# A change to a kernel

A Trainium2 kernel in raw Bass. Each change is traced through the code before it is run; then its result is given, and at the end why.

## The inputs

From the reference program:

~~~python
kernel_name = 'mk_early_fusion_embed_d2_tok_img512_r4_c29094'
~~~

The reference program's inputs, by name, type and shape:

~~~text
x: float32 [32, 3, 224, 224]
x_txt: int32 [32, 77]
L0_tok_conv_w: float32 [768, 128]
L0_tok_conv_b: float32 [128]
L0_tok_cls_token: float32 [1, 1, 128]
L0_tok_pos_embed: float32 [1, 197, 128]
L0_tok_ln1_w: float32 [4, 128]
L0_tok_ln1_b: float32 [4, 128]
L0_tok_qkv_w: float32 [4, 128, 384]
L0_tok_qkv_b: float32 [4, 384]
L0_tok_proj_w: float32 [4, 128, 128]
L0_tok_proj_b: float32 [4, 128]
L0_tok_ln2_w: float32 [4, 128]
L0_tok_ln2_b: float32 [4, 128]
L0_tok_fc1_w: float32 [4, 128, 256]
L0_tok_fc1_b: float32 [4, 256]
L0_tok_fc2_w: float32 [4, 256, 128]
L0_tok_fc2_b: float32 [4, 128]
L0_tok_norm_w: float32 [128]
L0_tok_norm_b: float32 [128]
L0_txt_word2sememe: float32 [8000, 512]
L0_txt_W: float32 [512, 128]
L0_attn_w_qkv: float32 [384, 128]
L0_attn_w_agg: float32 [128, 128]
L0_attn_b_agg: float32 [128]
L0_ffn_ln_in_g: float32 [128]
L0_ffn_ln_in_b: float32 [128]
L0_ffn_router_w: float32 [128, 16]
L0_ffn_router_b: float32 [16]
L0_ffn_ew1: float32 [16, 128, 512]
L0_ffn_eb1: float32 [16, 512]
L0_ffn_ew2: float32 [16, 512, 128]
L0_ffn_eb2: float32 [16, 128]
L0_ffn_sw1: float32 [128, 256]
L0_ffn_sb1: float32 [256]
L0_ffn_sw2: float32 [256, 128]
L0_ffn_sb2: float32 [128]
L0_ffn_ff_ln_g: float32 [128]
L0_ffn_ff_ln_b: float32 [128]
L0_ffn_ff_w1: float32 [128, 512]
L0_ffn_ff_b1: float32 [512]
L0_ffn_ff_w2: float32 [512, 128]
L0_ffn_ff_b2: float32 [128]
L1_attn_W_qkv: float32 [128, 384]
L1_attn_b_qkv: float32 [384]
L1_attn_W_out: float32 [128, 128]
L1_attn_b_out: float32 [128]
L1_attn_W_gate: float32 [128, 128]
L1_attn_b_gate: float32 [128]
L1_attn_pos_bias: float32 [43, 8]
L1_attn_scale_embed: float32 [43, 16]
L1_attn_if_gain: float32 [8]
L1_attn_disp_amp: float32 [8]
L1_ffn_Wg: float32 [128, 8]
L1_ffn_W1: float32 [8, 128, 256]
L1_ffn_b1: float32 [8, 256]
L1_ffn_W2: float32 [8, 256, 128]
L1_ffn_b2: float32 [8, 128]
~~~

## The kernel

This version passes the check below. Parts that the changes do not touch are left out, as marked.

~~~python
import math
from contextlib import ExitStack
import concourse.bass as bass
from concourse import mybir
F32 = mybir.dt.float32
BF16 = mybir.dt.bfloat16
I32 = mybir.dt.int32
ACT = mybir.ActivationFunctionType
ALU = mybir.AluOpType
AX = mybir.AxisListType
P = 128
BATCH = 32
HEADS, HD = 8, 16
SLOT = 32
EPS = 1e-5
RSQRT_MAGIC = float(0x5F3759DF)
class Semaphores:
    FIRST = 110
    def __init__(self, nc, ctx):
        self.nc, self.ctx, self.next = nc, ctx, self.FIRST
    def take(self, name):
        self.next += 1
        return self.ctx.enter_context(self.nc.semaphore(name, num=self.next - 1))
    def finish(self):
        self.nc.all_engine_barrier(sems_to_clear=range(self.FIRST, self.next))
class Geometry:
    def __init__(self, tokens):
        self.tokens = tokens
        self.tiles = -(-tokens // P)
        self.start = [t * P for t in range(self.tiles - 1)] + [tokens - P]
        self.own = [0] * (self.tiles - 1) + [P - (tokens - (self.tiles - 1) * P)]
def rsqrt(e, linked, v, y, s):
    linked(e.tensor_scalar(y.bitcast(I32), v.bitcast(I32), -0.5, RSQRT_MAGIC, ALU.mult, ALU.add))
    for _ in range(3):
        linked(e.tensor_tensor(s, y, y, ALU.mult))
        linked(e.scalar_tensor_tensor(s, s, -0.5, v, ALU.mult, ALU.mult))
        linked(e.scalar_tensor_tensor(y, s, 1.5, y, ALU.add, ALU.mult))
def chain(e, sig):
    count = [0]
    def linked(ins):
        count[0] += 1
# ... lines 42 to 48 stand in the diff
    N = layers * rounds
    mlp = "fc1" in w
    wide = nt * T <= 512
    jobs = [(h, list(range(nt))) for h in range(HEADS)] if wide else \
        [(h, [t]) for h in range(HEADS) for t in range(nt)]
    Jb = len(jobs)
    J = G * Jb
    JW = (nt if wide else 1) * T
    QUAD = len(jobs) // 2
    PV_LAG = 3
    SLOTS = 10 if wide else 20
    FIRST_S = 18 if wide else 26
    FC_GAP = 4 if mlp else 0
    PER = J + FC_GAP
    FIRST_ST = PER + (4 if wide else 14)
    LAST_STATS = FIRST_ST + J + PV_LAG + 10
    assert not mlp or 2 * PER + 14 > LAST_STATS
    def order_of():
        tick = {}
        def put(at, *ev):
            tick.setdefault(at, []).append(ev)
        for k in range(N):
            r = k * PER
            for g in range(G):
# ... lines 73 to 84 left out
                for j in range(g * Jb, (g + 1) * Jb):
                    put(r + FIRST_ST + j, "st", k, g, j)
                    if j % QUAD == QUAD - 1:
                        put(r + FIRST_ST + j + PV_LAG, "pv", k, g, j)
                end = r + FIRST_ST + (g + 1) * Jb + PV_LAG
                put(end - 1, "os", k, g, 0)
                put(end + 2, "o", k, g, 0)
                put(end + 5, "oT", k, g, 0)
                put(end + 8, "proj", k, g, 0)
                if mlp:
                    c = r + LAST_STATS
                    put(end + 10, "statsC", k, g, 0)
                    put(c + 4 + 3 * g, "z2", k, g, 0)
# ... lines 98 to 104 stand in the diff
            order += tick[t]
        return order
    order = order_of()
    two = 1 if wide else 2
    NGB = 3 if wide else 2
    needs = {"yT": 1, "qk": two, "v": 1, "m": 1, "o": two, "oT": 1, "proj": 1, "y2T": 1, "fc1": 1, "fc2": 1}
    use, uses = {}, 0
    for ev, k, g, _ in order:
        for i in range(needs.get(ev, 0)):
            use[ev, k, g, i] = (uses % NGB, uses // NGB)
# ... lines 115 to 117 left out
    with ExitStack() as ctx:
        sems = Semaphores(nc, ctx)
        def sb(name, shape, dt=F32):
            return ctx.enter_context(nc.sbuf_tensor(f"{tag}_{name}", shape, dt))
        def signal(name):
            return sems.take(f"{tag}_{name}")
        LW = min(layers, 2)
        Wqk = sb("Wqk", [P, LW, 2 * P])
        Wv = sb("Wv", [P, LW, P])
        bvm = sb("bvm", [P, LW, nt, P])
# ... lines 128 to 149 left out
        OS = sb("OS", [P, 2, T])
        RD = sb("RD", [P, 8 * nt])
        ON = sb("ON", [P, G, nt, P])
        OT = sb("OT", [P, G, nt, P])
        if mlp:
# ... lines 155 to 166 stand in the diff
        scr = nc.dram_tensor(f"{tag}_scr", (G, 2, 3, P, T), BF16).ap()
        gready = [signal(f"gready{i}") for i in range(NGB)]
        gfree = [signal(f"gfree{i}") for i in range(NGB)]
        z_ready = signal("z_ready")
# ... lines 171 to 191 left out
        h2_biased = signal("h2_biased")
        hid_ready = signal("hid_ready")
        rs_ready = signal("rs_ready")
        own = signal("own")
# ... lines 196 to 201 stand in the diff
                     (bvm[:, to, :, :], w["bvm"][l]), (colsA[:, to, :], w["cols"][l]),
                     (rowp[:, to, :], w["rows"][l:l + 1, 0, :].to_broadcast([P, P])), (Wp[:, to, :], w["proj"][l])]
            if mlp:
                loads += [(W1[:, to, :], w["fc1"][l]), (W2[:, to, :, :], w["fc2"][l].rearrange("(c a) b -> a c b", a=P)),
                          (rowf[:, to, :], w["rows"][l:l + 1, 1, :].to_broadcast([P, P]))]
            return loads
        NW = len(weight_loads(0))
        def weights_of(e, k, g):
            if k % rounds == 0 and g == 0:
                l = k // rounds
                e.wait_ge(weights_in[l % LW], 16 * NW * (l // LW + 1))
        def image(k, g):
            return H[:, k % rounds * G + g, :, :]
        def bank_of(e, key):
            b, n = use[key]
            if n > 0:
                e.wait_ge(gfree[b], n)
            return GB[b], gready[b]
        def filled(e, key):
            b, n = use[key]
            e.wait_ge(gready[b], n + 1)
            return GB[b], gfree[b]
        with nc.Block(no_gpsimd_drain=True) as block:
# ... lines 225 to 230 stand in the diff
                for ev, k, g, j in order:
                    l = k // rounds
                    u = k * G + g
                    if ev == "yT" and g == 0 and k % rounds == 4 and 2 <= l + 1 < layers:
                        b, n = use["fc2", l * rounds - 1, G - 1, 0]
                        e.wait_ge(gfree[b], n + 1)
# ... lines 237 to 242 stand in the diff
                            e.wait_ge(stacked[g], 96 * k)
                        e.dma_start(scr[g].rearrange("x p c t -> c x p t"), parts[:, g, :, :, :]).then_inc(spilled[g], 16)
                    if ev == "stack":
                        e.wait_ge(spilled[g], 16 * (k + 1))
# ... lines 247 to 253 left out
                                            scr[g, x, part:part + n, :, :]
                                            .rearrange("p (d h) t -> (p d) h t", h=HEADS)).then_inc(stacked[g], 16)
                    if ev == "m":
                        e.wait_ge(mT_ready, u + 1)
# ... lines 258 to 263 stand in the diff
                    lw, q, u = k // rounds % LW, k % 2, k * G + g
                    if ev in ("yT", "y2T"):
                        if ev == "yT":
                            weights_of(e, k, g)
# ... lines 268 to 272 left out
                        bank, done = bank_of(e, (ev, k, g, 0))
                        for t in range(nt):
                            mm = e.transpose(bank[:, geo.start[t]:geo.start[t] + P], z[:, t, :], ident[:, :])
                        mm.then_inc(done, 1)
                    if ev == "qk":
                        e.wait_ge(yT_ready, u + 1)
                        for x in range(2):
                            if x < two:
                                bank, done = bank_of(e, (ev, k, g, x))
# ... lines 282 to 284 left out
                            if x == 1 or not wide:
                                mm.then_inc(done, 1)
                    if ev == "v":
                        bank, done = bank_of(e, (ev, k, g, 0))
# ... lines 289 to 291 left out
                        mm.then_inc(done, 1)
# ... lines 293 to 316 left out
                    if ev == "m":
                        e.wait_ge(mp_ready, u + 1)
                        bank, done = bank_of(e, (ev, k, g, 0))
# ... lines 320 to 323 left out
                        mm.then_inc(done, 1)
# ... lines 325 to 339 left out
                    if ev == "o":
                        e.wait_ge(os_ready, u + 1)
                        for x in range(2):
                            if x < two:
                                bank, done = bank_of(e, (ev, k, g, x))
# ... lines 345 to 348 left out
                            if x == 1 or not wide:
                                mm.then_inc(done, 1)
                        e.wait_ge(done, use[ev, k, g, two - 1][1] + 1)
                        e.sem_inc(o_turned, 1)
                    if ev == "oT":
                        e.wait_ge(on_ready, u + 1)
                        bank, done = bank_of(e, (ev, k, g, 0))
                        for t in range(nt):
                            mm = e.transpose(bank[:, t * P:(t + 1) * P], ON[:, g, t, :], ident[:, :])
                        mm.then_inc(done, 1)
                    if ev == "proj":
                        e.wait_ge(oT_ready, u + 1)
                        bank, done = bank_of(e, (ev, k, g, 0))
# ... lines 362 to 364 left out
                        mm.then_inc(done, 1)
                    if ev == "fc1":
                        e.wait_ge(y2T_ready, u + 1)
                        bank, done = bank_of(e, (ev, k, g, 0))
# ... lines 369 to 371 left out
                        mm.then_inc(done, 1)
                    if ev == "fc2":
                        e.wait_ge(hid_ready, u + 1)
                        bank, done = bank_of(e, (ev, k, g, 0))
# ... lines 376 to 380 left out
                        mm.then_inc(done, 1)
            @block.scalar
            def _(e):
                def turned(k, g, ev, dst, wcol, bcol, ready):
                    bank, free = filled(e, (ev, k, g, 0))
                    cols = colsA[:, k // rounds % LW, :]
                    e.activation(dst, bank[:, 0:T], ACT.Identity, scale=cols[:, wcol:wcol + 1],
                                 bias=cols[:, bcol:bcol + 1]).then_inc(ready, 1)
                    e.wait_ge(ready, k * G + g + 1)
                    e.sem_inc(free, 1)
                e.wait_ge(prepared, 1)
                for ev, k, g, j in order:
                    lw, u = k // rounds % LW, k * G + g
                    if ev == "z":
                        e.wait_ge(rs_ready, k + 1)
# ... lines 396 to 401 stand in the diff
                    if ev == "y2T":
                        turned(k, g, ev, y2T[:, g, :], 4, 5, y2T_ready)
                    if ev == "qk":
                        if k > 0:
                            e.wait_ge(split2, 2 * (u - G + 1))
                        for x in range(2):
# ... lines 408 to 410 left out
                            a = e.activation(qk32[:, g, x, :], bank[:, at:at + T], ACT.Identity,
                                             bias=colsA[:, lw, x:x + 1])
# ... lines 413 to 415 left out
                        e.wait_ge(gfree[b], n + 1)
# ... lines 417 to 436 left out
                    if ev == "oT":
                        bank, free = filled(e, (ev, k, g, 0))
                        e.activation(OT[:, g, :, :].rearrange("p t c -> p (t c)"), bank[:, 0:nt * P],
                                     ACT.Identity).then_inc(oT_ready, 1)
                        e.wait_ge(oT_ready, u + 1)
                        e.sem_inc(free, 1)
                    if ev == "fc1":
                        bank, free = filled(e, (ev, k, g, 0))
                        for x in range(2):
                            a = e.activation(hid[:, g, x, :], bank[:, x * T:(x + 1) * T], ACT.Gelu,
                                             bias=colsA[:, lw, 6 + x:7 + x])
                        a.then_inc(free, 1)
                        b, n = use[ev, k, g, 0]
                        e.wait_ge(gfree[b], n + 1)
# ... lines 451 to 454 left out
            def _(e):
                for ev, k, g, j in order:
                    lw, u = k // rounds % LW, k * G + g
                    if ev == "qk":
                        weights_of(e, k, g)
                        e.wait_ge(qk_ready, u + 1)
                        if k > 0:
                            e.wait_ge(spilled[g], 16 * k)
                        for x in range(2):
                            e.tensor_copy(parts[:, g, x, 2 * x, :], qk32[:, g, x, :]).then_inc(split1, 1)
                        for x in range(2):
                            e.wait_ge(split1, 2 * u + 1 + x)
                            e.tensor_tensor(rest[:, g, x, :], qk32[:, g, x, :], parts[:, g, x, 2 * x, :],
                                            ALU.subtract).then_inc(split2, 1)
                        e.wait_ge(split2, 2 * u + 2)
                        e.tensor_copy(parts[:, g, :, 1, :], rest[:, g, :, :]).then_inc(split3, 1)
                        e.wait_ge(split3, u + 1)
# ... lines 472 to 477 stand in the diff
                    if ev == "y2T":
                        e.wait_ge(z2_ready, u + 1)
                        e.tensor_tensor(image(k, g), image(k, g), rowf[:, lw:lw + 1, :].to_broadcast([P, nt, P]),
                                        ALU.add).then_inc(h2_biased, 1)
            @block.vector
            def _(e):
                linked, links = chain(e, own)
                A, C = 0, G * nt
                def statistics(h, at, half):
                    for t in range(nt):
                        ins = e.bn_stats(st6[:, half * nt + t, :], h[:, t, :])
                    linked(ins)
                    for t in range(nt):
                        ins = e.bn_aggr(mv[:, at + t, :], st6[:, half * nt + t, :])
                    linked(ins)
# ... lines 493 to 499 stand in the diff
                                            mask[:, t:t + 1].unsqueeze(2).to_broadcast([P, G, HEADS]))
                ins.then_inc(prepared, 1)
                for ev, k, g, j in order:
# ... lines 503 to 513 stand in the diff
                            linked(e.tensor_scalar(var[:, n0:n1], mv[:, n0:n1, 1], EPS, None, ALU.add))
                            rsqrt(e, linked, var[:, n0:n1], rs[:, n0:n1], tmp[:, n0:n1])
                            e.scalar_tensor_tensor(nm[:, n0:n1], mv[:, n0:n1, 0], -1.0, rs[:, n0:n1],
                                                   ALU.mult, ALU.mult).then_inc(rs_ready, 1)
                    if ev == "z2":
                        if k > 0:
                            e.wait_ge(y2T_ready, u - G + 1)
                        for t in range(nt):
                            at = (G + g) * nt + t
                            ins = e.tensor_scalar(Z2[:, g, t, :], image(k, g)[:, t, :], mv[:, at, 0:1],
# ... lines 524 to 537 left out
                    if ev == "s":
# ... lines 539 to 544 left out
                        if j % Jb == Jb - 1:
# ... lines 546 to 549 left out
                            e.tensor_tensor(Mp[:, g, :, 2, :], Mr[:, g, :, :], Mp[:, g, :, 1, :],
                                            ALU.subtract).then_inc(mp_ready, 1)
# ... lines 552 to 563 left out
                    if ev == "o":
# ... lines 565 to 571 left out
                        for x in range(0 if wide else 2):
# ... lines 573 to 576 left out
                            e.tensor_tensor(
                                ON[:, g, :, x * 64:(x + 1) * 64].rearrange("p t (h d) -> p t h d", d=HD),
                                o4[:, :, :, 0:HD], rd.unsqueeze(3).to_broadcast([P, nt, 4, HD]),
                                ALU.mult).then_inc(free, 1)
                        b, n = use[ev, k, g, two - 1]
                        e.wait_ge(gfree[b], n + 1)
                        e.sem_inc(on_ready, 1)
                    if ev == "proj":
# ... lines 585 to 590 left out
                        e.wait_ge(gfree[b], n + 1)
                    if ev == "fc2":
                        e.wait_ge(h2_biased, u + 1)
                        bank, free = filled(e, (ev, k, g, 0))
                        e.tensor_tensor(image(k, g), bank[:, 0:nt * P].rearrange("p (t c) -> p t c", c=P),
                                        image(k, g), ALU.add).then_inc(free, 1)
        sems.finish()
def moe_phase(nc, tag, src, dst, cfg, w, ident):
    E, chunks, act, inner = cfg["experts"], cfg["chunks"], cfg["act"], cfg["inner"]
    S, F = cfg.get("shared", 0), cfg.get("ff_chunks", 0)
    HW = chunks * P
# ... lines 602 to 604 left out
    tokens = src.shape[0]
# ... lines 606 to 613 left out
    SG, GT, SC = 8, 4, 2
    NSG, NG = -(-NTI // SG), -(-NTI // GT)
    NSC = -(-NSG // SC)
    ZR, XR, YR, WR_, HR, RING, YGR, YTR = 3, 6, 4, 5, 2, 16, 3, 4
# ... lines 618 to 621 left out
    with ExitStack() as ctx:
        sems = Semaphores(nc, ctx)
        def sb(name, shape, dt=F32):
            return ctx.enter_context(nc.sbuf_tensor(f"{tag}_{name}", shape, dt))
        def signal(name):
            return sems.take(f"{tag}_{name}")
# ... lines 628 to 648 left out
        before = sb("before", [P, P])
# ... lines 650 to 667 left out
        moved = sb("moved", [P, SG, 2])
# ... lines 669 to 671 left out
        st6 = sb("st6", [P, SC * SG, 6])
        mv = sb("mv", [P, SC * SG, 2])
        var = sb("var", [P, SC * SG])
        rs = sb("rs", [P, SC * SG])
        tmp = sb("tmp", [P, SC * SG])
# ... lines 677 to 714 left out
        TB, GB, HB, YB = banks[0:2], banks[2:4], banks[4:6], banks[6:8]
        zs = nc.dram_tensor(f"{tag}_zs", (ROWS, P), F32).ap()
        ys = nc.dram_tensor(f"{tag}_ys", (NT * SW, P), F32).ap()
        x_in = [signal(f"x_in{i}") for i in range(NSC)]
# ... lines 719 to 721 left out
        own = signal("own")
# ... lines 723 to 763 left out
        out_ready = signal("out_ready")
        stored = signal("stored")
# ... lines 766 to 786 left out
        def pad(e, half):
            e.wait_ge(nrow_ready, 1)
            for x in range(half, E, 2):
                at = e.value_load(nrow[0:1, x:x + 1], min_val=0, max_val=E * CAP - SW)
                e.dma_start(zs[bass.ds(at, SW), :].rearrange("(b p) c -> p b c", p=P),
                            zeros[:, :].unsqueeze(1).to_broadcast([P, NB, P])).then_inc(padded, 16)
        with nc.Block() as block:
            @block.sync
            def _(e):
                for to, fr in x_loads[0]:
                    e.dma_start(to, fr).then_inc(x_in[0], 16)
                for to, fr in w_loads:
                    e.dma_start(to, fr).then_inc(w_in, 16)
                for i in range(1, NSC):
                    for to, fr in x_loads[i]:
                        e.dma_start(to, fr).then_inc(x_in[i], 16)
                for to, fr in we_loads:
                    e.dma_start(to, fr).then_inc(we_in, 16)
                e.wait_ge(set_up, 1)
                e.dma_start(zs[E * CAP:ROWS, :].rearrange("(k p) c -> p k c", p=P),
                            zeros[:, :].unsqueeze(1).to_broadcast([P, (E - 1) * NB, P])).then_inc(padded, 16)
# ... lines 808 to 811 left out
                def store(j):
# ... lines 813 to 826 left out
                for g in range(NG):
                    e.wait_ge(out_ready, g + 1)
# ... lines 829 to 836 left out
            def _(e):
# ... lines 838 to 1273 left out
                def finish(g):
                    nt, t0 = len(group_of[g]), group_of[g][0]
                    e.wait_ge(f_filled, g + 1)
                    e.tensor_tensor(X[:, t0:t0 + nt, :], YB[g % 2][:, 0:nt * P].rearrange("p (t c) -> p t c", c=P),
                                    X[:, t0:t0 + nt, :], ALU.add).then_inc(out_ready, 1)
# ... lines 1279 to 1312 left out
    rounds = [[(4 * r + 3 - x, 0) for x in range(4)] for r in range(len(near) // 4)]
    rounds.append([(o, far[0]) for o in reversed(far[0:3])] + [(far[3], far[3])])
    rounds.append([(o, o) for o in far[4:]])
    place = {o: (r // 4, x, r % 4) for r, four in enumerate(rounds) for x, (o, _) in enumerate(four)}
    return rounds, place
def dilated_phase(nc, tag, src, dst, w, ident):
    T = w["tokens"]
    geo = Geometry(T)
    nt = geo.tiles
    OFF = offsets_of(T)
    NO = len(OFF)
    NS, FOUR, B, LB = 3, 4, BATCH, 4
    PAD = OFF[-1]
    QUADS = -(-NO // FOUR)
    BBS, AVS, PRS, RING = 3, 5, 4, 3
    rounds, place = dilated_rounds(OFF)
    NR = len(rounds)
# ... lines 1330 to 1332 left out
    with ExitStack() as ctx:
        sems = Semaphores(nc, ctx)
        def sb(name, shape, dt=F32):
            return ctx.enter_context(nc.sbuf_tensor(f"{tag}_{name}", shape, dt))
        def signal(name):
            return sems.take(f"{tag}_{name}")
# ... lines 1339 to 1371 left out
        st6 = sb("st6", [P, nt, 6])
        mv = sb("mv", [P, 2, LB * nt, 2])
        var = sb("var", [P, LB * nt])
        rs = sb("rs", [P, LB * nt])
        tmp = sb("tmp", [P, LB * nt])
        banks = [ctx.enter_context(nc.psum_tensor(f"{tag}_ps{i}", [P, 512], F32)) for i in range(8)]
        SB, BB, AB, GB = banks[0:3], banks[3:6], banks[6], banks[7]
        x_in = [signal(f"x_in{b}") for b in range(B // LB)]
        loaded = signal("loaded")
        built = signal("built")
        own = signal("own")
# ... lines 1383 to 1404 left out
        out_ready = signal("out_ready")
        stored = signal("stored")
# ... lines 1407 to 1429 left out
        SC = [1 + 9 * r // 4 for r in range(NR)]
# ... lines 1431 to 1470 left out
        with nc.Block() as block:
            @block.sync
            def _(e):
                def batch(b):
                    for t in range(nt):
                        e.dma_start(X[:, b * LB:(b + 1) * LB, t, :],
                                    srcb[b * LB:(b + 1) * LB, geo.start[t]:geo.start[t] + P, :]
                                    .rearrange("b p c -> p b c")).then_inc(x_in[b], 16)
                batch(0)
                for to, fr in loads:
                    e.dma_start(to, fr).then_inc(loaded, 16)
                for b in range(1, B // LB):
                    batch(b)
                for g in range(B):
                    e.wait_ge(out_ready, g + 1)
                    e.dma_start(dstb[g, 0:(nt - 1) * P, :].rearrange("(t p) c -> p t c", p=P),
                                X[:, g, 0:nt - 1, :]).then_inc(stored, 16)
                    e.dma_start(dstb[g, (nt - 1) * P:T, :], X[geo.own[-1]:P, g, nt - 1, :]).then_inc(stored, 16)
                e.wait_ge(stored, 32 * B)
            @block.tensor
            def _(e):
# ... lines 1492 to 1506 left out
                for ev, g, i in pe_order:
# ... lines 1508 to 1519 left out
                    if ev == "sc":
# ... lines 1521 to 1529 left out
                        for x in sorted(range(len(rounds[i])), key=lambda x: -rounds[i][x][1]):
                            o, c = rounds[i][x]
                            s, gr, _ = place[o]
# ... lines 1533 to 1591 left out
            def _(e):
                e.wait_ge(loaded, 16 * len(loads))
                e.wait_ge(built, 2)
                for ev, g, i in act_order:
                    if ev == "yT":
                        e.wait_ge(g_filled, filled[ev, g, 0])
                        e.activation(yT[:, g % 2, :], GB[:, 0:T], ACT.Identity).then_inc(yT_ready, 1)
                    if ev == "qkv":
                        e.wait_ge(g_filled, filled[ev, g, i])
                        if i < 3:
                            to = (q[:, g % RING, :], kpad[:, g % RING, PAD:], vpad[:, g % RING, PAD:])[i]
                            e.activation(to, GB[:, 0:T], ACT.Identity, bias=cols[:, i:i + 1]).then_inc(qkv_ready, 1)
                        else:
                            e.activation(gt[:, g % RING, :], GB[:, 0:T], ACT.Tanh, scale=0.5,
                                         bias=cols[:, 5:6]).then_inc(qkv_ready, 1)
                            e.wait_ge(qkv_ready, 4 * (g + 1))
                            e.activation(gt[:, g % RING, :], gt[:, g % RING, :], ACT.Identity, scale=cols[:, 6:7],
                                         bias=cols[:, 6:7]).then_inc(gt_ready, 1)
                    if ev == "mT":
                        e.wait_ge(g_filled, filled[ev, g, 0])
                        e.activation(mT[0:HEADS, :], GB[0:HEADS, 0:T], ACT.Identity).then_inc(mT_ready, 1)
                    if ev == "spread":
# ... lines 1614 to 1616 left out
                        e.activation(R[:, g % 2, :], GB[:, 0:T], ACT.Identity).then_inc(r_copied, 1)
# ... lines 1618 to 1623 left out
            def _(e):
                e.wait_ge(loaded, 16 * len(loads))
                e.wait_ge(built, 2)
                for ev, g, i in pool_order:
                    if ev == "pv" and (i % FOUR == 3 or i == NO - 1):
                        n, c = i % FOUR + 1, OFF[i // FOUR * FOUR]
                        quad = g * QUADS + i // FOUR
                        e.wait_ge(av_ready, g * NO + i + 1)
                        av = AV[:, quad % AVS, :, :]
                        if n == FOUR:
                            pairs = av.rearrange("p (a b) t -> p a b t", b=2)
                            e.tensor_tensor(pairs[:, :, 0, c:T], pairs[:, :, 0, c:T], pairs[:, :, 1, c:T], ALU.add)\
                                .then_inc(half_ready, 1)
                        else:
                            e.tensor_tensor(av[:, 0, c:T], av[:, 0, c:T], av[:, 1, c:T], ALU.add)\
                                .then_inc(half_ready, 1)
                        e.wait_ge(half_ready, quad + 1)
                        e.tensor_tensor(av[:, 0, c:T], av[:, 0, c:T], av[:, 2, c:T], ALU.add).then_inc(quad_ready, 1)
                    if ev == "spread":
                        e.wait_ge(gt_ready, g + 1)
                        e.wait_ge(r_copied, g + 1)
                        e.tensor_tensor(R[:, g % 2, :], gt[:, g % RING, :], R[:, g % 2, :], ALU.mult)\
                            .then_inc(r_ready, 1)
                    if ev == "bias":
                        e.wait_ge(z_ready, g + 1)
                        e.tensor_tensor(X[:, g, :, :], X[:, g, :, :], bo[:, :].unsqueeze(1).to_broadcast([P, nt, P]),
                                        ALU.add).then_inc(x_biased, 1)
            @block.vector
            def _(e):
                linked, _n = chain(e, own)
# ... lines 1654 to 1657 left out
                e.wait_ge(loaded, 16 * len(loads))
# ... lines 1659 to 1669 left out
                for ev, g, i in dve_order:
                    if ev == "st":
                        if g % LB == 0:
                            e.wait_ge(x_in[g // LB], 16 * nt)
# ... lines 1674 to 1706 left out
                    if ev == "mx":
                        e.wait_ge(prod_used, (g + 1) * NR)
# ... lines 1709 to 1724 left out
                    if ev == "pv":
# ... lines 1726 to 1734 left out
                        e.tensor_tensor(AV[:, quad % AVS, i % FOUR, c:T], BB[j % BBS][:, c:T],
                                        vpad[:, g % RING, at + c:at + T], ALU.mult).then_inc(av_ready, 1)
                    if ev == "gated":
                        e.wait_ge(r_ready, g + 1)
                        e.wait_ge(av_used, (g + 1) * QUADS)
                        e.tensor_tensor(og[:, g % 2, :], AB[:, 0:T], R[:, g % 2, :], ALU.mult).then_inc(og_ready, 1)
                    if ev == "proj":
                        e.wait_ge(x_biased, g + 1)
                        e.wait_ge(g_filled, filled[ev, g, 0])
                        e.tensor_tensor(X[:, g, :, :], GB[:, 0:nt * P].rearrange("p (t c) -> p t c", c=P),
                                        X[:, g, :, :], ALU.add).then_inc(out_ready, 1)
        sems.finish()
def embed_phase(nc, H, hA, w, ident):
    geo = Geometry(IMAGE)
    nt, T = geo.tiles, geo.tokens
    KC = w["conv"].shape[0] // P
    S, SEM = TEXT, 512
    NC = SEM // P
    PAIRS, SLOTS, BANKS, TOS = BATCH // 2, 4, 3, 4
    with ExitStack() as ctx:
        sems = Semaphores(nc, ctx)
        def sb(name, shape, dt=F32):
            return ctx.enter_context(nc.sbuf_tensor(f"emb_{name}", shape, dt))
        def signal(name):
            return sems.take(f"emb_{name}")
# ... lines 1760 to 1774 left out
        stored = [signal(f"stored{i}") for i in range(TOS)]
# ... lines 1776 to 1782 left out
        own = signal("own")
        idx_in = signal("idx_in")
        idx_ready = signal("idx_ready")
        loaded = signal("loaded")
        set_up = signal("set_up")
        rowsA = hA.rearrange("(b t) c -> b t c", b=BATCH)
# ... lines 1789 to 1791 left out
        with nc.Block() as block:
            @block.sync
            def _(e):
                e.dma_start(idx[:, :], w["idx"]).then_inc(idx_in, 16)
                e.dma_start(XI[:, 0, :, :, :], w["x"][0]).then_inc(arrived[0], 16)
                for to, fr in loads:
                    e.dma_start(to, fr).then_inc(loaded, 16)
                for i in range(1, SLOTS):
                    e.dma_start(XI[:, i, :, :, :], w["x"][i]).then_inc(arrived[i], 16)
                for b in range(BATCH):
                    e.wait_ge(TO_ready, b + 1)
                    e.dma_start(rowsA[b, T:T + S, :], TO[:, b % TOS, :]).then_inc(stored[b % TOS], 16)
                    i = b // 2 + SLOTS
                    if b % 2 == 1 and i < PAIRS:
                        e.wait_ge(emb_filled, b + 1)
                        e.dma_start(XI[:, i % SLOTS, :, :, :], w["x"][i]).then_inc(arrived[i % SLOTS], 16)
                for i in range(TOS):
                    e.wait_ge(stored[i], 16 * (BATCH // TOS))
            @block.gpsimd
            def _(e):
                e.wait_ge(idx_ready, 1)
                for b in range(BATCH):
                    e.indirect_dma_start(TX[:, b, :], None, w["table"],
                                         bass.IndirectOffsetOnAxis(ap=idx[:, b:b + 1], axis=0))\
                        .then_inc(gathered[b], 16)
                for b in range(BATCH):
                    e.wait_ge(gathered[b], 16)
                e.dma_reset(range(gathered[0].num, gathered[-1].num + 1))
            @block.tensor
            def _(e):
                e.wait_ge(loaded, 16 * len(loads))
# ... lines 1823 to 1852 left out
            def _(e):
                for b in range(BATCH + 1):
                    if b < BATCH:
                        e.wait_ge(xb_filled, b + 1)
                        if b > 1:
                            e.wait_ge(yb_filled, b - 1)
                        e.activation(TXT[:, b % 2, :, :].rearrange("p c s -> p (c s)"), XB[b % 2][:, 0:NC * S],
                                     ACT.Identity).then_inc(TXT_ready, 1)
                    if b > 0:
                        y = b - 1
                        e.wait_ge(yb_filled, y + 1)
                        e.wait_ge(sum_ready, y + 1)
                        if y >= TOS:
                            e.wait_ge(stored[y % TOS], 16 * (y // TOS))
                        e.activation(TO[:, y % TOS, :], YB[y % 2][0:S, 0:P], ACT.Identity,
                                     scale=sums[:, y:y + 1]).then_inc(TO_ready, 1)
            @block.vector
            def _(e):
                linked, _n = chain(e, own)
                e.wait_ge(idx_in, 16)
                e.tensor_scalar(low[:, :], idx[:, :], 0.0, float(w["vocab"]), ALU.is_lt, ALU.mult)\
                    .then_inc(set_up, 1)
                e.wait_ge(set_up, 1)
                e.tensor_tensor(idx[:, :], idx[:, :], low[:, :], ALU.add).then_inc(set_up, 1)
                e.wait_ge(set_up, 2)
                e.tensor_scalar(idx[:, :], idx[:, :], 0.0, float(w["vocab"] - 1), ALU.max, ALU.min)\
                    .then_inc(idx_ready, 1)
                e.wait_ge(loaded, 16 * len(loads))
                linked(e.tensor_tensor(base[:, :, :], base[:, :, :], pos[:, :, :], ALU.add))
                for b in range(BATCH):
                    e.wait_ge(emb_filled, b + 1)
                    e.tensor_tensor(H[:, b, :, :], EB[b % BANKS][:, 0:nt * P].rearrange("p (t c) -> p t c", c=P),
                                    base[:, :, :], ALU.add).then_inc(h_ready, 1)
                    e.wait_ge(gathered[b], 16)
                    linked(e.tensor_reduce(sums[:, b:b + 1], TX[:, b, :], AX.X, ALU.add))
                    linked(e.tensor_scalar(sums[:, b:b + 1], sums[:, b:b + 1], 1e-6, P ** -0.5,
# ... lines 1889 to 1974 stand in the diff
    hA, hB, hC, hD = (nc.dram_tensor(f"h{x}", (BATCH * TOKENS, P), F32).ap() for x in "ABCD")
    flat = out.rearrange("b t c -> (b t) c")
    with ExitStack() as ctx:
        ident = ctx.enter_context(nc.sbuf_tensor("ident", [P, P], F32))
        identb = ctx.enter_context(nc.sbuf_tensor("identb", [P, P], BF16))
        ident_in = ctx.enter_context(nc.semaphore("ident_in"))
        with nc.Block() as block:
            @block.sync
            def _(e):
                e.dma_start(ident[:, :], d["ident"]).then_inc(ident_in, 16)
            @block.vector
            def _(e):
                e.wait_ge(ident_in, 16)
                e.tensor_copy(identb[:, :], ident[:, :])
        with nc.sbuf_tensor("H", [P, BATCH, 2, P], F32) as H:
            embed_phase(nc, H, hA, dict(conv=d["conv_w"], base=d["emb_base"], pos=d["pos"], W=d["txt_W"],
                                        idx=d["idx"], table=d["table"], vocab=d["table"].shape[0],
# ... lines 1992 to 2006 stand in the diff
        dilated_phase(nc, "dil", hC, hD, {**{k[4:]: v for k, v in d.items() if k.startswith("dil_")},
                                          "tokens": TOKENS}, ident)
        moe_phase(nc, "moe1", hD, flat, dict(experts=8, chunks=2, width=2 * P, act=ACT.Gelu_apprx_tanh, inner=False,
                                             temperature=1.0),
                  {k[5:]: v for k, v in d.items() if k.startswith("moe1_")}, ident)
def kernel(**inputs):
# ... lines 2013 to 2025 left out
    def dispatch_consts(experts, tokens, width):
        tiles = -(-tokens // width)
        at = np.arange(P, dtype=np.float32)
# ... lines 2029 to 2033 left out
    def keys_mask(tokens):
        geo = Geometry(tokens)
# ... lines 2036 to 2038 left out
    def value_bias(bias, tokens):
        geo = Geometry(tokens)
        rows = np.zeros((P, geo.tiles, P), np.float32)
# ... lines 2042 to 2044 left out
    OFF = offsets_of(TOKENS)
    NO, NS = len(OFF), 3
    rounds, place = dilated_rounds(OFF)
# ... lines 2048 to 2054 left out
        at, x, slot = place[o]
# ... lines 2056 to 2073 left out
    layers = range(4)
# ... lines 2075 to 2126 left out
~~~

## The check

Each version is built for the chip and then run in the instruction-level simulator with its race detector on. The run must end, and the outputs must be finite and agree with the reference within bounds. A version can fail by a data race, a semaphore race, a deadlock, NaN or inf, wrong values, a read of memory that it has not written, or a refusal by the build. The simulator fills memory that was never written with NaN and refuses most reads of bytes that still belong to an earlier tile.

## Change 1, to the kernel above

~~~diff
--- before.py
+++ after.py
@@ -42,7 +42,7 @@
         ins.then_inc(sig, 1)
         e.wait_ge(sig, count[0])
     return linked, count
-def attention_phase(nc, tag, H, tokens, group, layers, w, ident, identb, mask_in):
+def attention_phase(nc, tag, H, tokens, group, layers, w, ident, identb, mask_in, source=None, result=None, norm=None):
     geo = Geometry(tokens)
     T, nt = tokens, geo.tiles
     G, rounds = group, BATCH // group
@@ -98,7 +98,13 @@
                     put(c + 19 + g, "y2T", k, g, 0)
                     put(r + FIRST_ST + J + PER + g, "fc1", k, g, 0)
                     put(r + FIRST_ST + J + PER + 5 + 2 * g, "fc2", k, g, 0)
-        for k in range(N + 3):
+                    if k >= N - rounds:
+                        put(r + 3 * PER + 7 + 2 * g, "statsD", k, g, 0)
+                        put(r + 3 * PER + 17 + 4 * g, "zD", k, g, 0)
+                        put(r + 3 * PER + 20 + 4 * g, "storeD", k, g, 0)
+                else:
+                    put(end + 10, "store", k, g, 0)
+        for k in range(N + 5):
             put((k - 1) * PER + 14, "rsqrt", k, 0, 0)
         order = []
         for t in sorted(tick):
@@ -155,12 +161,14 @@
             Z2 = sb("Z2", [P, G, nt, P])
             y2T = sb("y2T", [P, G, T])
             hid = sb("hid", [P, G, 2, T])
-        st6 = sb("st6", [P, 2 * nt, 6])
-        mv = sb("mv", [P, 2 * G * nt, 2])
-        var = sb("var", [P, 2 * G * nt])
-        rs = sb("rs", [P, 2 * G * nt])
-        nm = sb("nm", [P, 2 * G * nt])
-        tmp = sb("tmp", [P, 2 * G * nt])
+            Wn = sb("Wn", [P, 2, P])
+            NR = sb("NR", [P, G, nt, P])
+        st6 = sb("st6", [P, 3 * nt, 6])
+        mv = sb("mv", [P, 3 * G * nt, 2])
+        var = sb("var", [P, 3 * G * nt])
+        rs = sb("rs", [P, 3 * G * nt])
+        nm = sb("nm", [P, 3 * G * nt])
+        tmp = sb("tmp", [P, 3 * G * nt])
         banks = [ctx.enter_context(nc.psum_tensor(f"{tag}_ps{i}", [P, 512], F32)) for i in range(8)]
         SB, GB = banks[0:4], banks[8 - NGB:8]
         OB = [banks[4][:, 0:T], banks[4][:, 2 * P:2 * P + T]] if wide else [banks[4][:, 0:T], banks[5][:, 0:T]]
@@ -196,6 +204,11 @@
         weights_in = [signal(f"weights_in{x}") for x in range(LW)]
         ready = signal("ready")
         prepared = signal("prepared")
+        x_in = [signal(f"x_in{x}") for x in range(BATCH // 4 if source is not None else 0)]
+        n_ready = signal("n_ready")
+        n_scaled = signal("n_scaled")
+        n_done = signal("n_done")
+        stored = [signal(f"stored{g}") for g in range(G)]
         def weight_loads(l):
             to = l % LW
             loads = [(Wqk[:, to, :], w["qkv"][l, :, 0:2 * P]), (Wv[:, to, :], w["qkv"][l, :, 2 * P:3 * P]),
@@ -225,6 +238,14 @@
             @block.sync
             def _(e):
                 e.dma_start(mask[:, :], mask_in).then_inc(ready, 16)
+                if norm is not None:
+                    e.dma_start(Wn[:, :, :], norm.rearrange("(o a) b -> o (a b)", o=1).to_broadcast([P, 2 * P]))\
+                        .then_inc(ready, 16)
+                for x in range(len(x_in)):
+                    for t in range(nt):
+                        e.dma_start(H[:, 4 * x:4 * x + 4, t, :],
+                                    source[4 * x:4 * x + 4, geo.start[t]:geo.start[t] + P, :]
+                                    .rearrange("b p c -> p b c")).then_inc(x_in[x], 16)
                 for l in range(LW):
                     for dst, src in weight_loads(l):
                         e.dma_start(dst, src).then_inc(weights_in[l], 16)
@@ -237,6 +258,18 @@
                         e.wait_ge(weights_in[(l + 1) % LW], 16 * NW * ((l + 1) // LW))
                         for dst, src in weight_loads(l + 1):
                             e.dma_start(dst, src).then_inc(weights_in[(l + 1) % LW], 16)
+                    if ev in ("store", "storeD"):
+                        if ev == "store":
+                            b, n = use["proj", k, g, 0]
+                            e.wait_ge(gfree[b], n + 1)
+                            rows = image(k, g)
+                        else:
+                            e.wait_ge(n_done, u - (N - rounds) * G + 1)
+                            rows = NR[:, g, :, :]
+                        for t in range(nt):
+                            o = geo.own[t]
+                            e.dma_start(result[k % rounds * G + g, geo.start[t] + o:geo.start[t] + P, :],
+                                        rows[o:P, t, :]).then_inc(stored[g], 16)
                     if ev == "split":
                         e.wait_ge(parts_ready, 2 * (u + 1))
                         if k > 0:
@@ -258,6 +291,8 @@
                         for p in range(3):
                             e.dma_start(QS[96 + p:97 + p, k % 2, g, :, :], MT[p * HEADS:(p + 1) * HEADS, g, :])\
                                 .then_inc(m_stacked[g], 16)
+                for g in range(G):
+                    e.wait_ge(stored[g], 16 * nt * rounds)
             @block.tensor
             def _(e):
                 for ev, k, g, j in order:
@@ -396,6 +431,15 @@
                         at = g * nt + j
                         e.activation(Z[:, g, j, :], image(k, g)[:, j, :], ACT.Identity, scale=rs[:, at:at + 1],
                                      bias=nm[:, at:at + 1]).then_inc(z_ready, 1)
+                    if ev == "zD":
+                        e.wait_ge(rs_ready, k + 5)
+                        if k > N - rounds:
+                            e.wait_ge(stored[g], 16 * nt * (k - N + rounds))
+                        for t in range(nt):
+                            at = (2 * G + g) * nt + t
+                            a = e.activation(NR[:, g, t, :], image(k, g)[:, t, :], ACT.Identity, scale=rs[:, at:at + 1],
+                                             bias=nm[:, at:at + 1])
+                        a.then_inc(n_ready, 1)
                     if ev == "yT":
                         weights_of(e, k, g)
                         turned(k, g, ev, yT[:, g, :], 2, 3, yT_ready)
@@ -472,6 +516,15 @@
                         for x in range(2):
                             e.tensor_tensor(parts[:, g, x, 2 - 2 * x, :], rest[:, g, x, :], parts[:, g, x, 1, :],
                                             ALU.subtract).then_inc(parts_ready, 1)
+                    if ev == "zD":
+                        done = u - (N - rounds) * G + 1
+                        e.wait_ge(ready, 32)
+                        e.wait_ge(n_ready, done)
+                        e.tensor_tensor(NR[:, g, :, :], NR[:, g, :, :], Wn[:, 0:1, :].to_broadcast([P, nt, P]),
+                                        ALU.mult).then_inc(n_scaled, 1)
+                        e.wait_ge(n_scaled, done)
+                        e.tensor_tensor(NR[:, g, :, :], NR[:, g, :, :], Wn[:, 1:2, :].to_broadcast([P, nt, P]),
+                                        ALU.add).then_inc(n_done, 1)
                     if ev == "split":
                         e.tensor_tensor(image(k, g), image(k, g), rowp[:, lw:lw + 1, :].to_broadcast([P, nt, P]),
                                         ALU.add).then_inc(h_biased, 1)
@@ -493,7 +546,7 @@
                 e.memset(KS[96:128, :, :, :, :], -1.0)
                 linked(e.memset(VA[:, :, :, :, :, :], 0.0))
                 linked(e.memset(table[:, :], 0.0))
-                e.wait_ge(ready, 16)
+                e.wait_ge(ready, 32 if norm is not None else 16)
                 for b in range(2):
                     for t in range(nt):
                         ins = e.tensor_copy(VA[:, b, :, t, :, HD],
@@ -503,11 +556,20 @@
                     lw, q, u = k // rounds % LW, k % 2, k * G + g
                     if ev == "statsC":
                         statistics(image(k, g), C + g * nt, 1)
+                    if ev == "statsD":
+                        statistics(image(k, g), (2 * G + g) * nt, 2)
                     if ev == "statsA":
+                        if x_in:
+                            e.wait_ge(x_in[(k * G + g) // 4], 16 * nt)
                         statistics(image(k, g), A + g * nt, 0)
                     if ev == "rsqrt":
                         n0 = A if 0 <= k < N else C
                         n1 = 2 * G * nt if mlp and 0 <= k - 3 < N else G * nt
+                        if mlp and k - 4 >= N - rounds:
+                            n1 = 3 * G * nt
+                            n0 = 2 * G * nt if k - 3 >= N else n0
+                            if k - 4 > N - rounds:
+                                e.wait_ge(n_ready, (k - 4 - N + rounds) * G)
                         if n0 < n1:
                             if k > 0:
                                 e.wait_ge(z_ready, min(k, N) * G * nt)
@@ -1889,86 +1951,6 @@
                                            ALU.add, ALU.mult))
                     e.reciprocal(sums[:, b:b + 1], sums[:, b:b + 1]).then_inc(sum_ready, 1)
         sems.finish()
-def final_norm_phase(nc, H, hA, wb, group=4):
-    geo = Geometry(197)
-    nt, T, G, rounds = geo.tiles, geo.tokens, group, BATCH // group
-    with ExitStack() as ctx:
-        sems = Semaphores(nc, ctx)
-        def sb(name, shape):
-            return ctx.enter_context(nc.sbuf_tensor(f"fin_{name}", shape, F32))
-        W = sb("W", [P, 2, P])
-        N = sb("N", [P, G, nt, P])
-        st6 = sb("st6", [P, G, nt, 6])
-        mv = sb("mv", [P, G, nt, 2])
-        var, rs, tmp = (sb(x, [P, G * nt]) for x in ("var", "rs", "tmp"))
-        n_ready = sems.take("fin_n_ready")
-        out_ready = sems.take("fin_out_ready")
-        own = sems.take("fin_own")
-        stored = sems.take("fin_stored")
-        loaded = sems.take("fin_loaded")
-        rowsA = hA.rearrange("(b t) c -> b t c", b=BATCH)
-        with nc.Block() as block:
-            @block.sync
-            def _(e):
-                e.dma_start(W[:, :, :], wb.rearrange("(o a) b -> o (a b)", o=1).to_broadcast([P, 2 * P]))\
-                    .then_inc(loaded, 16)
-                e.wait_ge(loaded, 16)
-        with nc.Fori(0, rounds) as r:
-            with nc.Block(no_gpsimd_drain=True) as block:
-                @block.vector
-                def _(e):
-                    linked, _n = chain(e, own)
-                    def h(g):
-                        return H[:, bass.ds(r * G + g, 1), :, :].rearrange("p o t c -> p (o t) c")
-                    for g in range(G):
-                        for t in range(nt):
-                            ins = e.bn_stats(st6[:, g, t, :], h(g)[:, t, :])
-                    linked(ins)
-                    for g in range(G):
-                        for t in range(nt):
-                            ins = e.bn_aggr(mv[:, g, t, :], st6[:, g, t, :])
-                    linked(ins)
-                    linked(e.tensor_scalar(var[:, :], mv[:, :, :, 1].rearrange("p g t -> p (g t)"), EPS, None,
-                                           ALU.add))
-                    rsqrt(e, linked, var[:, :], rs[:, :], tmp[:, :])
-                    for g in range(G):
-                        for t in range(nt):
-                            ins = e.tensor_scalar(N[:, g, t, :], h(g)[:, t, :], mv[:, g, t, 0:1],
-                                                  rs[:, g * nt + t:g * nt + t + 1], ALU.subtract, ALU.mult)
-                        linked(ins)
-                        e.tensor_tensor(N[:, g, :, :], N[:, g, :, :],
-                                        W[:, 0:1, :].to_broadcast([P, nt, P]), ALU.mult).then_inc(n_ready, 1)
-                @block.gpsimd
-                def _(e):
-                    for g in range(G):
-                        e.wait_ge(n_ready, g + 1)
-                        e.tensor_tensor(N[:, g, :, :], N[:, g, :, :], W[:, 1:2, :].to_broadcast([P, nt, P]),
-                                        ALU.add).then_inc(out_ready, 1)
-                @block.sync
-                def _(e):
-                    for g in range(G):
-                        e.wait_ge(out_ready, g + 1)
-                        to = rowsA[bass.ds(r * G + g, 1)].rearrange("o t c -> (o t) c")
-                        e.dma_start(to[0:P, :], N[:, g, 0, :]).then_inc(stored, 16)
-                        e.dma_start(to[P:T, :], N[geo.own[1]:P, g, 1, :]).then_inc(stored, 16)
-                    e.wait_ge(stored, 32 * G)
-            nc.all_engine_barrier(sems_to_clear=range(n_ready.num, stored.num + 1))
-        sems.finish()
-def move_phase(nc, tag, H, geo, rows, store):
-    with ExitStack() as ctx:
-        sems = Semaphores(nc, ctx)
-        moved = sems.take(f"{tag}_moved")
-        r = rows.rearrange("(b t) c -> b t c", b=BATCH)
-        with nc.Block() as block:
-            @block.sync
-            def _(e):
-                for t in range(geo.tiles):
-                    s, o = geo.start[t], geo.own[t] if store else 0
-                    out = r[:, s + o:s + P, :].rearrange("b p c -> p b c")
-                    sb = H[o:P, :, t, :]
-                    e.dma_start(*((out, sb) if store else (sb, out))).then_inc(moved, 16)
-                e.wait_ge(moved, 16 * geo.tiles)
-        sems.finish()
 IMAGE, TEXT = 197, 77
 TOKENS = IMAGE + TEXT
 def build(nc, d, out):
@@ -1992,15 +1974,15 @@
                                         x=d["x"]), ident)
             attention_phase(nc, "vit", H, IMAGE, 4, 4,
                             dict(qkv=d["vit_qkv"], proj=d["vit_proj"], cols=d["vit_cols"], rows=d["vit_rows"],
-                                 bvm=d["vit_bvm"], fc1=d["vit_fc1"], fc2=d["vit_fc2"]), ident, identb, d["mask_image"])
-            final_norm_phase(nc, H, hA, d["norm_wb"])
+                                 bvm=d["vit_bvm"], fc1=d["vit_fc1"], fc2=d["vit_fc2"]), ident, identb, d["mask_image"],
+                            result=hA.rearrange("(b t) c -> b t c", b=BATCH), norm=d["norm_wb"])
         with nc.sbuf_tensor("H3", [P, BATCH, 3, P], F32) as H:
-            move_phase(nc, "in0", H, Geometry(TOKENS), hA, False)
             attention_phase(nc, "att", H, TOKENS, 2, 1,
                             dict(qkv=d["att_qkv"], proj=d["att_proj"], cols=d["att_cols"], rows=d["att_rows"],
                                  bvm=d["att_bvm"]),
-                            ident, identb, d["mask_all"])
-            move_phase(nc, "out0", H, Geometry(TOKENS), hB, True)
+                            ident, identb, d["mask_all"],
+                            source=hA.rearrange("(b t) c -> b t c", b=BATCH),
+                            result=hB.rearrange("(b t) c -> b t c", b=BATCH))
         moe_phase(nc, "moe0", hB, hC, dict(experts=16, chunks=4, width=P, act=ACT.Silu, inner=True, shared=2,
                                            shared_scale=0.25, ff_chunks=4, temperature=0.7),
                   {k[5:]: v for k, v in d.items() if k.startswith("moe0_")}, ident)
~~~

### Trace

1. The hunks in order.
 - Signature: adds `source`, `result`, `norm`.
 - Schedule: adds `statsD`, `zD`, `storeD` (last layer, mlp) or `store` (no mlp); `rsqrt` range goes from N+3 to N+5.
 - Buffers: `Wn`, `NR`; `st6`, `mv`, `var`, `rs`, `nm`, `tmp` grow by half.
 - Semaphores: `x_in`, `n_ready`, `n_scaled`, `n_done`, `stored[g]`.
 - Sync: loads of `Wn` and of H from `source`; stores from `image` or `NR`; a final wait on `stored`.
 - Scalar: `zD` writes `NR`.
 - GpSimd: `zD` multiplies and adds `Wn` in `NR`.
 - Vector: `ready` threshold 32 with a norm; `statsD`; `x_in` wait in `statsA`; wider `rsqrt` ranges.
 - `final_norm_phase` and `move_phase` are removed, with their barriers; the calls change.

2. Numbers for "vit": T=197, nt=2, G=4, layers=4, rounds=8, N=32. `wide` holds (394), so Jb=8, J=32, PER=36, FIRST_ST=40, LAST_STATS=85. With r=36k: `fc2` at r+113+2g, `statsD` at r+115+2g (last r+121), `rsqrt` k+4 at r+122, `zD` at r+125+4g, `storeD` at r+128+4g. Each event lies after its producer in the list, so the order itself closes no cycle.

3. Does `rs_ready` reach `k + 5` for `zD`? Every `rsqrt` in this phase must increment.
 - k=0..31: n0=0, n1 at least 8.
 - k=28..31: n1=24.
 - k=32..34: n0=8, n1=24.
 - k=35: k-3=32, so n0=16, n1=24.
 - k=36: again 16..24.
 All satisfy `if n0 < n1`. For zD k=24 the threshold is 29, reached by rsqrt 28; for k=31 it is 36, reached by rsqrt 35. The extra rsqrt 36 waits for `n_ready` at (36-4-32+8)*4 = 32, exactly the 8*4 increments of `zD`. No hang.

4. Is `rs[16:24]` overwritten too early? rsqrt 29 waits `n_ready` >= 4, meaning the four zD of round 24. That is the previous reader of those columns. Columns 16..23 of `mv` are first read at rsqrt 28, after the four statsD of k=24 at r+115..121. Written before read.

5. `NR` reuse: zD k=25 waits `stored[g]` >= 32, the two DMAs of round 24. The next pair is issued only after `n_done`, which follows that wait, so no later DMA can fill the count. GpSimd waits `n_ready` = done, then `n_scaled` between its two operations; sync waits `n_done` = u-96+1. GpSimd touches SBUF only. Last wait: 16*2*8=256 per g, which matches the total.

6. `Wn` and the mask: both increment `ready`, and 32 is the full sum, so the mixture does no harm. GpSimd also waits 32 before using `Wn`.

7. "att": T=274, nt=3, G=2, N=16; `x_in[(k*G+g)//4]` has index at most 7 and threshold 48 with three DMAs, all the increments it gets. Vector reads H after this wait; Scalar's `z` follows `rs_ready`. `store` waits on the `gfree` increment attached to the `proj` write, then reads `image`; with one layer no image is rewritten. Final threshold is 16*3*16=768. For k>=16 in this phase n0=n1=6, so rsqrt does nothing.

8. Now the neighbours of `statsD` on Vector. Who wrote `image(k, g)` last? The `fc2` event: `e.tensor_tensor(image(k, g), bank[...], image(k, g), ALU.add).then_inc(free, 1)`. Its branch ends there, followed by `sems.finish()`, with no wait on that `free` in it. `statsD` is only `statistics(image(k, g), (2 * G + g) * nt, 2)`, whose first instruction is `e.bn_stats(st6[...], h[:, t, :])`, a read of the same bytes.

9. Could another Vector event with a `linked` wait lie between? Take k=31, g=0: fc2 at r+113, statsD at r+115. No rounds 32 and up exist. Round 31's printed Vector-side work is earlier: the last proj at r+83, statsC up to r+85, z2 up to r+98. rsqrt ticks are r+86 and r+122. Within tick r+115, g=0's `statsD` was put before g=1's `fc2`, and `order += tick[t]` keeps that. Lines 73 to 84 are left out, but the events there head the per-round pipeline and feed the printed `st` events, so they cannot fall this late in round 31 without breaking their consumers. Vector therefore issues the add and then `bn_stats` directly. For g=1,2,3 the pattern repeats: fc2 g, then statsD g.

10. Does the queue close it? The Trainium skill's VectorE page states that the DRAIN between two operations does not make a same-engine read-after-write safe: a following operation saw the tail of the previous output stale, and a semaphore or an intervening Vector operation removes this. For g=0 the first `bn_stats` (t=0) has neither and reads the tile that the add writes. The second has one instruction between, but still no semaphore.

11. Does the kernel treat such pairs as needing a wait elsewhere? `proj` ends with `e.wait_ge(gfree[b], n + 1)` before its `statsC`, and every statistics step goes through `linked`. `fc2` had no reader on Vector close behind; its output used to meet the final norm only after `sems.finish()`. The removed barrier was the ordering.

12. Could the earlier `filled` wait help? It waits on `gready`, the matmul's increment, issued before the add. It says nothing about the add's completion. `h2_biased` likewise precedes it.

13. Scalar's `zD` reads `image` after `rs_ready`, behind the linked statistics, which complete after the in-order add; that one is ordered. The growth in SBUF is about 5 KiB per partition in "vit"; a total cannot be formed from the printed lines.

14. Weighing: schedule, thresholds, stores and buffer reuse close. The pair fc2 then statsD in the last layer, bare at least in round 31, is a read after write on Vector that no semaphore orders. It is met on every schedule, since program order fixes it. The race detector is expected to report it before any comparison of values.

Verdict before the run: it fails with a data race (chance of passing: 7 in 100).

### Result

The version failed with a data race.

~~~text
RaceCondition: Single-core race (core 0)
READ(H) without proper synchronization with prior op WRITE(H) which is DVE instruction #4256, but this READ is only synchronized with DVE instructions through #4255.
Prior Instruction I-36748 : DVE TensorTensor wait:S[vit_gready0]>=401 out=[dt.float32@H_set+4352:[[8192, 128], [1, 256]]] in=[dt.float32@vit_ps5_set:[[512, 128], [1, 256]], dt.float32@H_set+4352:[[8192, 128], [1, 256]]] op=AluOpType.add  update:S[vit_gfree0]++1
Current Instruction I-36753 : DVE BNStats out=[dt.float32@vit_st6_set+24:[[36, 128], [1, 6]]] in=[dt.float32@H_set+4352:[[8192, 128], [1, 128]]] 
  F
~~~

## Trying a fix

Steps 8 to 10 found this fault. `H_set+4352` is image 17, so k=28, g=1; `vit_st6_set+24` is row 2*nt of `st6`, `statsD` with t=0. Its `BNStats` trails DVE #4256, the `fc2` add signalling `vit_gfree0`, while synchronised only through #4255.

~~~diff
--- before.py
+++ after.py
@@ -558,4 +558,6 @@
                         statistics(image(k, g), C + g * nt, 1)
                     if ev == "statsD":
+                        b, n = use["fc2", k, g, 0]
+                        e.wait_ge(gfree[b], n + 1)
                         statistics(image(k, g), (2 * G + g) * nt, 2)
                     if ev == "statsA":
~~~

The wait counts the increment attached to the `fc2` add, so every `statsD` reads a finished image. That add is two ticks earlier on Vector, so the wait cannot block itself. A later increment of `gfree[b]` follows TensorE's own wait for n + 1 and is ordered. No space or semaphore is added. What remains is a fault hidden behind the first, in the left-out lines or the SBUF loads and stores, which the trace found closed. Chance of passing: 88 in 100.

The patched version passed the check.

The pass confirms that waiting on the increment of the `fc2` add removes the reported race and that no second fault shows in the check, though the patched version was not run on a chip. The patch cures the fault and adds no more order than this read needs. It gives up only the issue of `statsD` while that add is unfinished; the fused schedule stays. No other printed place shows the same slip.

## Why change 1 failed

The deciding rule is the checker's, from its message: a Vector read of bytes that Vector wrote must be synchronised with that write, and queue order is not enough. A wait on the write's own increment does this, and so does a wait on the increment of a later Vector compute instruction. Before the change, Vector read the last layer's result only after the `sems.finish()` of `attention_phase`. That barrier is still there, but `statsD` reads ahead of it.

The Trainium skill's VectorE page measured a stale tail, while the reported read takes the first 128 of the 256 columns written. Harm on a chip is therefore unclear.

The trace in hindsight. The verdict before the run was right. Step 8 decided it by finding no wait between the `fc2` add and `bn_stats`, and step 12 by ruling out `gready`.

Step 9 placed it with "Take k=31, g=0" and step 14 with "at least in round 31". The pair reported was in round 28, g=1. For g=0 of that round, the linked `statsC` of round 29, g=2, lies between `fc2` and `statsD`: it stands at r+113, after the `fc2` of that tick. Earlier rounds of the last layer likely had a linked `statsA` of round k+4 in between, but its `put` is left out.

Step 10 says of the first `bn_stats` that it "has neither", under a measurement of a stale tail. That instruction reads the first 128 columns, so the measurement does not cover it. The second takes the tail, with one instruction between.

Step 11 ends with "The removed barrier was the ordering", which is false. The `sems.finish()` that ordered the pair belongs to `attention_phase` and was not removed; the change moved the reads ahead of it.

Step 9 rests in part on left-out lines 73 to 84, and step 7 on the left-out `proj` write. The patched version's pass bears out steps 3, 5 and 7 in the simulator, and shows that the SBUF total which step 13 could not form fits.

To carry over. When a phase is fused into its producer's stream and its reads no longer follow a barrier, check that each new Vector read of data written on Vector comes after a wait on the increment of that write or of a later Vector compute instruction, or after an explicit drain. A wait on the matmul's increment does not order it.
